# A change to a kernel

A Trainium2 kernel in raw Bass. Each change is traced through the code before it is run; then its result is given, and at the end why.

## The inputs

From the reference program:

~~~python
kernel_name = 'mk_xattn_ffn_d1_seqx_r8_0faba2'
~~~

The reference program's inputs, by name, type and shape:

~~~text
x: float32 [128, 64, 128]
ctx_1024: float32 [128, 64, 128]
L0_ffn_gate_w: float32 [8, 128]
L0_ffn_beta: float32 [8]
L0_ffn_gate_proj_w: float32 [8, 128, 256]
L0_ffn_up_proj_w: float32 [8, 128, 256]
L0_ffn_down_proj_w: float32 [8, 256, 128]
L0_ffn_shared_gate_w: float32 [1, 128, 256]
L0_ffn_shared_up_w: float32 [1, 128, 256]
L0_ffn_shared_down_w: float32 [1, 256, 128]
~~~

## The kernel

This version passes the check below. Parts that the changes do not touch are left out, as marked.

~~~python
from contextlib import ExitStack
import concourse.bass as bass
from concourse import mybir
F32 = mybir.dt.float32
BF16 = mybir.dt.bfloat16
U32 = mybir.dt.uint32
I32 = mybir.dt.int32
ALU = mybir.AluOpType
ACT = mybir.ActivationFunctionType
AX_X = mybir.AxisListType.X
P = 128
EPS = 1e-5
MASKED = -1e30
def pair_path(E):
    path = []
    for a in range(E - 1):
        row = [(a, b) for b in range(a + 1, E)]
        path += row if a % 2 == 0 else row[::-1]
    return path
def build(nc, x, ctx_in, ctx_cols, gate_w, beta, gate_proj, up_proj, down_proj, shared_gate, shared_up,
          shared_down, out, sorted_rows):
    B, T, D = x.shape
    E, _, M = gate_proj.shape
    N = B * T
    MC = M // P
    K = 2
    GT = 4
    GN = GT * P
    NB = GN // T
    G = N // GN
    SCALE = float(D) ** -0.5
    ID, IDX, WT = D, D + 1, D + 1 + K
    ROW = D + 1 + 2 * K
    path = pair_path(E)
    Q = len(path)
    STRIDE = 32
    STEP = STRIDE * P
    WINDOW = P + STEP
    LT = Q - 1
    LEFT = P + STEP + Q
    LAST = P + STRIDE * N - STEP
    assert Q < STRIDE and LEFT + LT * STEP < LAST
    SLOTS = N // P
    FULL = -(-(N - Q * (P - 1)) // P)
    EXTRAS = Q - 1
    PAIRS = SLOTS + (EXTRAS + 1) // 2
    NO_TOKEN = 1 << 24
    CODE = 64.0
    WN = 2 * M
    FILL = 4
    DN = MC * D
    assert T == 64 and D == P and M == 2 * P and E == 8
    fresh, earlier = [None] * Q, [None] * Q
    for j in range(1, Q):
        fresh[j] = next(e for e in path[j] if e not in path[j - 1])
        earlier[j] = max((q for q in range(j) if fresh[j] in path[q]), default=None)
    x_rows = x.rearrange("b s d -> (b s) d").rearrange("(g t p) d -> g p t d", g=G, t=GT)
    out_flat = out.rearrange("b s d -> (b s) d")
    out_rows = out_flat.rearrange("(g t p) d -> g p t d", g=G, t=GT)
    ctx_rows = ctx_in.rearrange("b s d -> (b s) d").rearrange("(g t p) d -> g p t d", g=G, t=GT)
    with ExitStack() as ctx:
        def sb(name, shape, dt=F32):
            return ctx.enter_context(nc.sbuf_tensor(name, shape, dt))
        def sem(name):
            return ctx.enter_context(nc.semaphore("s_" + name))
        ident = sb("ident", [P, P])
        ident_bf = sb("ident_bf", [P, P], BF16)
        steps_bf = sb("steps_bf", [P, P], BF16)
        before_bf = sb("before_bf", [P, P], BF16)
        last_row = sb("last_row", [P, P])
        mask = sb("mask", [P, GT, P], BF16)
        expert_64 = sb("expert_64", [P, E])
        pair_e = sb("pair_e", [P, 2, Q])
        pair_64 = sb("pair_64", [P, 2, Q])
        pair_code = sb("pair_code", [P, Q])
        list_start = sb("list_start", [P, Q])
        slot_start = sb("slot_start", [P, 1])
        left_row = sb("left_row", [P, LT])
        ones_q = sb("ones_q", [P, 2 * Q])
        fresh_e = sb("fresh_e", [P, Q])
        padding = sb("padding", [P, FILL, ROW])
        beta_all = sb("beta_all", [P, E])
        WARM = 16
        warm = sb("warm", [P, GN], BF16)
        W = sb("W", [P, E * WN])
        W_down = sb("W_down", [P, E * DN])
        shared_gu = sb("shared_gu", [P, 2, M])
        shared_dn = sb("shared_dn", [P, MC, D])
        router = sb("router", [E, D])
        router_T = sb("router_T", [D, E])
        RX, RC, RR, RG, RT = 5, 4, 7, 4, 4
        x_sb = sb("x_sb", [P, RX, GT, D])
        c_sb = sb("c_sb", [P, RC, GT, D])
        c_T = sb("c_T", [D, RC, GN])
        stats = sb("stats", [P, 2, GT, 6])
        moments = sb("moments", [P, 2, GT, 2])
        minus_half = sb("minus_half", [P, GT])
        var_eps = sb("var_eps", [P, 2, GT])
        rstd = sb("rstd", [P, 2, 2, GT])
        shift = sb("shift", [P, 2, 2, GT])
        xn = sb("xn", [P, GT, D])
        xn_T = sb("xn_T", [D, GN])
        neg_max = sb("neg_max", [P, GT])
        probs = sb("probs", [P, GT, P])
        row_sum = sb("row_sum", [P, GT])
        inv_sum = sb("inv_sum", [P, GT])
        probs_T = sb("probs_T", [P, GT, P])
        x2 = sb("x2", [P, RG, GT, D])
        rows = sb("rows", [P, RR, GT, ROW])
        xn2_T = sb("xn2_T", [D, RT, GN])
        biased = sb("biased", [P, GT, E])
        top8 = sb("top8", [P, GT, 8])
        top_index = sb("top_index", [P, GT, 8], U32)
        code = sb("code", [P, GT])
        tanh_l = sb("tanh_l", [P, GT, E])
        sigmoid = sb("sigmoid", [P, GT, E])
        is_chosen = sb("is_chosen", [P, GT, K, E])
        picked = sb("picked", [P, GT, K, E])
        chosen = sb("chosen", [P, GT, Q], BF16)
        list_next = sb("list_next", [P, Q])
        rank = sb("rank", [P, GT, Q])
        slot = sb("slot", [P, RR, GT], I32)
        silu_g = sb("silu_g", [P, MC, GN])
        hid = sb("hid", [P, 2, MC, GN])
        acc = sb("acc", [P, 2, GT, D])
        count_i = sb("count_i", [P, Q], I32)
        whole_i = sb("whole_i", [P, Q], I32)
# ... lines 128 to 151 left out
        extra_e = sb("extra_e", [P, Q])
        extra_row = sb("extra_row", [P, Q], I32)
        extra_f = sb("extra_f", [P, Q])
        extra_at = sb("extra_at", [P, Q], I32)
        NR, AHEAD, TX, TW, NO, NL = 16, 6, 3, 8, 8, 4
        tile_in = sb("tile_in", [P, NR, ROW])
        left_in = sb("left_in", [P, NL, ROW])
        tile_T = sb("tile_T", [D, TX, 2, P])
        W_slot = sb("W_slot", [P, TX, 2, WN])
        t_match = sb("t_match", [P, TW, 2, K])
        t_weight = sb("t_weight", [P, TW, 2])
        t_silu = sb("t_silu", [P, 2 * M])
        t_hid = sb("t_hid", [P, 2, 2 * M])
        t_part = sb("t_part", [P, 2, D])
        t_out = sb("t_out", [P, NO, D])
        extra_sum = sb("extra_sum", [P, (SLOTS - FULL) * D])
        gu_pair = [ctx.enter_context(nc.psum_tensor(f"gu_pair{i}", [P, 2, 512], F32)) for i in range(2)]
        high = [ctx.enter_context(nc.psum_tensor(f"bank{i}", [P, 512], F32)) for i in range(4, 8)]
        banks = [gu_pair[i // 2][:, i % 2] for i in range(4)] + [b[:, :] for b in high]
        A, C, O, X, G0, U0, G1, Y = banks
        L = O[:, 0:GT * E]
        R = O[:, P:P + GT * Q]
        gate_up_pair, tile_pair, Y_pair = ((A, C), (O, X)), (G0, U0), (G1, Y)
        XP = (EXTRAS + 1) // 2
        TILES = SLOTS + EXTRAS
        def slot_of(i):
            return i if i < FULL else i - XP if i >= FULL + XP else None
        def extras_of(i):
            return [] if slot_of(i) is not None else [j for j in range(2 * (i - FULL), 2 * (i - FULL) + 2) if j < EXTRAS]
        def tiles_of(i):
            if i < FULL:
                return [i]
            return [FULL + j for j in extras_of(i)] or [slot_of(i) + EXTRAS]
        def passes(i):
            if slot_of(i) is not None:
                return [(0, None), (0, None)]
            return [(h, j + 1) for h, j in enumerate(extras_of(i))]
        def pair_of(q):
            return q if q < FULL else q + XP
        def weights_at(i):
            return (i if i < FULL + XP else i + (FULL + XP) % 2) % TW
        def weighed_with(i):
            q = slot_of(i)
            if q is None:
                return [i]
            if (q if q < FULL else q - FULL) % 2:
                return []
            return [i, i + 1] if slot_of(i + 1) is not None and q + 1 < SLOTS else [i]
        def outs_until(i):
            return tiles_of(i)[-1] + 1
        s_const, s_pairs, s_fresh, s_warm, s_warm_up = sem("const"), sem("pairs"), sem("fresh"), sem("warm"), sem("warm_up")
        s_list_start = sem("list_start")
        s_x_in = [sem(f"x_in{i}") for i in range(RX)]
        s_c_in = [sem(f"c_in{i}") for i in range(RC)]
        s_cT_in = [sem(f"cT_in{i}") for i in range(RC)]
        s_shared_in, s_shared_dn_in, s_gate_up_in, s_down_in = (
            sem("shared_in"), sem("shared_dn_in"), sem("gate_up_in"), sem("down_in"))
# ... lines 209 to 215 left out
        s_normal = [sem(f"normal{n}") for n in range(3)]
        s_xn_transposed, s_xn_T, s_scores = sem("xn_transposed"), sem("xn_T"), sem("scores")
        s_row_max, s_exp, s_inv_sum = sem("row_max"), sem("exp"), sem("inv_sum")
        s_probs_transposed, s_probs_T, s_attended, s_x2 = (
            sem("probs_transposed"), sem("probs_T"), sem("attended"), sem("x2"))
        s_token_number = sem("token_number")
        s_xn2_transposed, s_xn2_T = sem("xn2_transposed"), sem("xn2_T")
# ... lines 223 to 225 left out
        s_is_chosen, s_picked, s_weights = sem("is_chosen"), sem("picked"), sem("weights")
        s_rank_mm, s_rank, s_list_next, s_slot = sem("rank_mm"), sem("rank"), sem("list_next"), sem("slot")
        s_scattered = [sem(f"scattered{i}") for i in range(RR)]
        s_gate = [sem(f"gate{m}") for m in range(MC)]
# ... lines 230 to 240 left out
        s_t_in = [sem(f"t_in{i}") for i in range(NR)]
        s_t_transposed, s_tile_T, s_t_match, s_t_weight = sem("t_transposed"), sem("tile_T"), sem("t_match"), sem("t_weight")
        s_W_slot, s_first_tile_T = sem("W_slot"), sem("first_tile_T")
        s_t_gate, s_t_up, s_t_silu, s_t_hid = sem("t_gate"), sem("t_up"), sem("t_silu"), sem("t_hid")
        s_t_down, s_t_part, s_t_out = sem("t_down"), sem("t_part"), sem("t_out")
        s_t_added = [sem(f"t_added{i}") for i in range(NR)]
        CONSTS = 18
        PAIR_STEPS, FRESH_STEPS = 14, 9
        CLEAR = 3
        def scatters(g):
            return 16 * GT * (g // RR + 1)
        def sync_program(e):
            def load_x(g):
                if g >= RX:
                    e.wait_ge(s_x2, g - RX + 1)
                e.dma_start(x_sb[:, g % RX], x_rows[g]).then_inc(s_x_in[g % RX], 16)
            def load_c(g):
                if g >= RC:
                    e.wait_ge(s_attended, g - RC + 1)
                e.dma_start(c_T[:, g % RC], ctx_cols[:, g * GN:(g + 1) * GN]).then_inc(s_cT_in[g % RC], 16)
                e.dma_start(c_sb[:, g % RC], ctx_rows[g]).then_inc(s_c_in[g % RC], 16)
            def store(g):
                e.wait_ge(s_summed, g + 1)
                e.dma_start(out_rows[g], acc[:, g % 2]).then_inc(s_stored[g % 2], 16)
            def store_left(j):
                e.wait_ge(s_left_in[j % NL], 16 * (j // NL + 1))
                e.dma_start(left_rows(j), left_in[:, j % NL]).then_inc(s_left_out[j % NL], 16)
            def load_tile(n):
                if n == 0:
                    for g in range(G - RR, G):
                        e.wait_ge(s_scattered[g % RR], scatters(g))
                if n == FULL:
                    for j in range(LT - NL, LT):
                        e.wait_ge(s_left_out[j % NL], 16 * (j // NL + 1))
                if n >= NR:
                    m = n - NR
                    if FULL <= m < FULL + EXTRAS:
                        i = FULL + (m - FULL) // 2
                        e.wait_ge(s_t_transposed, i + 1)
                        e.wait_ge(s_t_weight, i + 1)
                    else:
# ... lines 282 to 284 left out
            def load_rows(n):
# ... lines 286 to 289 left out
                upto = next(end for end in (FULL, FULL + EXTRAS, TILES) if n < end)
                m = min(4, upto - n)
                if n < FULL:
                    where = slot_row[0:1, n:n + m]
# ... lines 294 to 349 left out
        def left_rows(j):
            return sorted_rows[bass.DynSlice(LEFT + j * STEP, P, STRIDE), :]
        def gpsimd_program(e):
            imprecise = dict(allow_small_or_imprecise_dtypes=True)
            def powers(g, n):
                e.wait_ge(s_var_eps[n], g + 1)
                if g >= 2:
                    e.wait_ge(s_normal[n], g - 1)
                    if n == 0:
                        e.wait_ge(s_normal[2], g - 1)
                e.tensor_tensor(rstd[:, n, g % 2], var_eps[:, n], minus_half[:], ALU.pow).then_inc(s_rstd[n], 1)
            def normalise_x(g):
                e.wait_ge(s_rstd[0], g + 1)
                if g:
                    e.wait_ge(s_xn_transposed, g)
                for i in range(GT // 2):
                    r = e.tensor_scalar(xn[:, i], x_sb[:, g % RX, i], moments[:, 0, i, 0:1],
                                        rstd[:, 0, g % 2, i:i + 1], ALU.subtract, ALU.mult)
                r.then_inc(s_normal[0], 1)
            def token_numbers(g):
                if g >= RR:
                    e.wait_ge(s_scattered[g % RR], scatters(g - RR))
                e.iota(rows[:, g % RR, :, ID:ID + 1].bitcast(I32), pattern=[[P, GT], [0, 1]], base=g * GN,
                       channel_multiplier=1).then_inc(s_token_number, 1)
            def sigmoids(g):
                e.wait_ge(s_tanh, g + 1)
                if g:
                    e.wait_ge(s_picked, g)
                e.tensor_scalar(sigmoid[:, :, :], tanh_l[:, :, :], 0.5, 0.5, ALU.mult, ALU.add).then_inc(s_sigmoid, 1)
            def pick(g):
                e.wait_ge(s_is_chosen, g + 1)
                e.wait_ge(s_sigmoid, g + 1)
                if g:
                    e.wait_ge(s_weights, g)
                e.tensor_tensor(picked[:, :, :, :], is_chosen[:, :, :, :],
                                sigmoid[:, :, :].rearrange("p t (a e) -> p t a e", a=1).broadcast_to([P, GT, K, E]),
                                ALU.mult).then_inc(s_picked, 1)
            def scatter(g):
                if g == 0:
                    e.wait_ge(s_none_out, 48)
                e.wait_ge(s_slot, g + 1)
                e.wait_ge(s_weights, g + 1)
                e.wait_ge(s_index, g + 1)
                e.wait_ge(s_normal[1], g + 1)
                e.wait_ge(s_token_number, g + 1)
                for i in range(GT):
                    e.indirect_dma_start(
                        sorted_rows, bass.IndirectOffsetOnAxis(ap=slot[:, g % RR, i:i + 1], axis=0),
                        rows[:, g % RR, i, :], None).then_inc(s_scattered[g % RR], 16)
            def gather_left(j):
                if j == 0:
                    e.wait_ge(s_left_index, 1)
                    for g in range(G - RR, G):
                        e.wait_ge(s_scattered[g % RR], scatters(g))
                if j >= NL:
                    e.wait_ge(s_left_out[j % NL], 16 * (j // NL))
                e.indirect_dma_start(
                    left_in[:, j % NL], None, sorted_rows[0:WINDOW, :],
                    bass.IndirectOffsetOnAxis(ap=left_index[:, j:j + 1], axis=0)).then_inc(s_left_in[j % NL], 16)
            def numbers(s_done, before, *sequences):
                steps = before
                for where, values in sequences:
                    at = 0
                    while at < Q:
# ... lines 414 to 418 left out
                        if steps:
                            e.wait_ge(s_done, steps)
                        e.iota(where[:, at:at + n], pattern=[[step, n]], base=values[at], channel_multiplier=0,
                               **imprecise).then_inc(s_done, 1)
                        steps += 1
# ... lines 424 to 426 left out
            def pair_numbers():
                steps = numbers(s_pairs, 0, (pair_e[:, 0], [a for a, _ in path]), (pair_e[:, 1], [b for _, b in path]))
                assert steps == PAIR_STEPS, steps
            def fresh_numbers():
                steps = numbers(s_fresh, 0, (fresh_e[:, :], [0] + [f + int(CODE) for f in fresh[1:]]))
                assert steps == FRESH_STEPS, steps
            def add_to_out(q):
                i = q if q < FULL else q + XP
                e.wait_ge(s_t_out, outs_until(i))
                if q == 0:
                    e.wait_ge(s_stored[0], 16 * G // 2)
                    e.wait_ge(s_stored[1], 16 * G // 2)
                e.indirect_dma_start(
                    out_flat, bass.IndirectOffsetOnAxis(ap=tile_in[:, tiles_of(i)[0] % NR, ID:ID + 1].bitcast(I32), axis=0),
                    t_out[:, q % NO], None, bounds_check=N - 1, oob_is_err=False, compute_op=ALU.add
                ).then_inc(s_t_added[q % NR], 16)
            e.memset(ident[:], 0.0).then_inc(s_const, 1)
            e.wait_ge(s_const, 1)
            e.affine_select(out=ident[:], in_=ident[:], compare_op=ALU.not_equal, fill=1.0,
                            base=0, pattern=[[-1, P]], channel_multiplier=1).then_inc(s_const, 1)
            e.wait_ge(s_const, 2)
            e.tensor_copy(ident_bf[:], ident[:]).then_inc(s_const, 1)
            e.wait_ge(s_const, 3)
            e.memset(steps_bf[:], float(STRIDE)).then_inc(s_const, 1)
            e.wait_ge(s_const, 4)
            e.affine_select(out=before_bf[:], in_=steps_bf[:], compare_op=ALU.is_gt, fill=0.0,
                            base=0, pattern=[[1, P]], channel_multiplier=-1).then_inc(s_const, 1)
            e.wait_ge(s_const, 5)
            e.memset(mask[:], 0.0).then_inc(s_const, 1)
            e.wait_ge(s_const, 6)
            e.affine_select(out=mask[:], in_=mask[:], compare_op=ALU.is_ge, fill=MASKED, base=0,
                            pattern=[[0, GT], [-1, P]], channel_multiplier=1).then_inc(s_const, 1)
            e.wait_ge(s_const, 7)
            e.memset(mask[T:P, :, 0:T], MASKED).then_inc(s_const, 1)
            e.wait_ge(s_const, 8)
            e.memset(minus_half[:], -0.5).then_inc(s_const, 1)
            e.wait_ge(s_const, 9)
            powers(0, 0)
            normalise_x(0)
            e.memset(padding[:, :, :], 0.0).then_inc(s_const, 1)
            e.wait_ge(s_const, 10)
            e.memset(padding[:, :, ID:ID + 1].bitcast(I32), NO_TOKEN).then_inc(s_const, 1)
            e.wait_ge(s_const, 11)
            e.iota(expert_64[:], pattern=[[1, E]], base=int(CODE), channel_multiplier=0, **imprecise).then_inc(s_const, 1)
            e.wait_ge(s_const, 12)
            def more_consts():
                e.iota(list_start[:], pattern=[[1, Q]], base=P, channel_multiplier=0, **imprecise).then_inc(s_const, 1)
                e.wait_ge(s_const, 13)
                e.iota(slot_start[:], pattern=[[0, 1]], base=0, channel_multiplier=STEP, **imprecise).then_inc(s_const, 1)
                e.wait_ge(s_const, 14)
                e.iota(left_row[:], pattern=[[STEP, LT]], base=0, channel_multiplier=STRIDE, **imprecise).then_inc(s_const, 1)
                e.wait_ge(s_const, 15)
                e.memset(ones_q[:], 1.0).then_inc(s_const, 1)
                e.wait_ge(s_const, 16)
                e.memset(last_row[:], 0.0).then_inc(s_const, 1)
                e.wait_ge(s_const, 17)
                e.affine_select(out=last_row[:], in_=last_row[:], compare_op=ALU.not_equal, fill=1.0,
                                base=1 - P, pattern=[[0, P]], channel_multiplier=1).then_inc(s_const, 1)
                e.wait_ge(s_const, CONSTS)
            for it in range(G + 5):
# ... lines 487 to 511 left out
        def scalar_program(e):
            def normalise(g):
                e.wait_ge(s_shift[1], g + 1)
                if g >= RR:
                    e.wait_ge(s_scattered[g % RR], scatters(g - RR))
                for i in range(GT):
                    r = e.activation(rows[:, g % RR, i, 0:D], x2[:, g % RG, i], ACT.Identity,
                                     bias=shift[:, 1, g % 2, i:i + 1], scale=rstd[:, 1, g % 2, i:i + 1])
                r.then_inc(s_normal[1], 1)
            def shift_x(g):
                e.wait_ge(s_shift[0], g + 1)
                if g:
                    e.wait_ge(s_xn_transposed, g)
                for i in range(GT // 2, GT):
                    r = e.activation(xn[:, i], x_sb[:, g % RX, i], ACT.Identity,
                                     bias=shift[:, 0, g % 2, i:i + 1], scale=rstd[:, 0, g % 2, i:i + 1])
                r.then_inc(s_normal[2], 1)
            def copy_xn_T(g):
                e.wait_ge(s_xn_transposed, g + 1)
                if g:
                    e.wait_ge(s_scores, g)
                e.activation(xn_T[:], A, ACT.Copy, scale=SCALE).then_inc(s_xn_T, 1)
            def exponentials(g):
                S = A.rearrange("p (t k) -> p t k", t=GT)
                e.wait_ge(s_row_max, g + 1)
                if g:
                    e.wait_ge(s_probs_transposed, g)
                    e.wait_ge(s_inv_sum, g)
                for i in range(GT):
                    r = e.activation(probs[:, i], S[:, i], ACT.Exp, bias=neg_max[:, i:i + 1],
                                     accum_out=row_sum[:, i:i + 1])
                r.then_inc(s_exp, 1)
            def copy_probs_T(g):
                e.wait_ge(s_probs_transposed, g + 1)
                if g:
                    e.wait_ge(s_attended, g)
                r = e.activation(probs_T[:, :, :].rearrange("p t k -> p (t k)"), C, ACT.Copy)
                r.then_inc(s_probs_T, 1)
            def copy_xn2_T(g):
                e.wait_ge(s_xn2_transposed, g + 1)
                if g >= RT:
                    e.wait_ge(s_logits, g - RT + 1)
                    e.wait_ge(s_up[0], g - RT + 1)
                    e.wait_ge(s_up[1], g - RT + 1)
                e.activation(xn2_T[:, g % RT], X, ACT.Copy).then_inc(s_xn2_T, 1)
            def tanh_logits(g):
                e.wait_ge(s_biased, g + 1)
                if g:
                    e.wait_ge(s_sigmoid, g)
                e.activation(tanh_l[:, :, :], L.rearrange("p (t e) -> p t e", t=GT), ACT.Tanh, scale=0.5).then_inc(s_tanh, 1)
            def silu_gates(g):
                e.wait_ge(s_gate[0], g + 1)
                e.wait_ge(s_gate[1], g + 1)
                if g:
                    e.wait_ge(s_hid[0], g)
                    e.wait_ge(s_hid[1], g)
                e.activation(silu_g[:, 0], G0, ACT.Silu)
                e.activation(silu_g[:, 1], G1, ACT.Silu).then_inc(s_silu, 1)
            def copy_first_tile_T(i):
                e.wait_ge(s_t_transposed, i + 1)
                e.activation(tile_T[:, i, 0], tile_pair[i][:, 0:P], ACT.Copy).then_inc(s_first_tile_T, 1)
            def load_slot_experts(q):
                n = min(4, SLOTS - q)
                _, e_of = nc.values_load_multi_w_load_instructions(
                    slot_pair[0:1, q:q + n, :].rearrange("p n k -> p (n k)"), [mybir.EngineType.Activation], min_val=0, max_val=E - 1,
                    skip_runtime_bounds_check_because="the table holds numbers of experts")
                for j in range(n):
                    experts[q + j] = e_of[j * K:(j + 1) * K]
            def copy_W(q):
                if q == 0:
                    e.wait_ge(s_slot_pair, 1)
                    e.wait_ge(s_gate_up_in, 32)
                if q not in experts:
                    load_slot_experts(q)
                if q >= TX:
                    e.wait_ge(s_t_up, pair_of(q - TX) + 1)
                for h in range(K):
                    r = e.activation(W_slot[:, q % TX, h], W[:, bass.ds(experts[q][h] * WN, WN)], ACT.Copy)
                r.then_inc(s_W_slot, 1)
            experts = {}
            def silu(i):
                n = len(passes(i))
                e.wait_ge(s_t_gate, i + 1)
                if i:
                    e.wait_ge(s_t_hid, i)
                e.activation(t_silu[:, 0:n * M], gate_up_pair[i % 2][0][:, 0:n * M], ACT.Silu).then_inc(s_t_silu, 1)
# ... lines 598 to 622 left out
        def vector_program(e):
            def statistics(g, n):
# ... lines 625 to 627 left out
                else:
                    src = x2[:, g % RG]
                    e.wait_ge(s_x2, g + 1)
                if g:
                    e.wait_ge(s_moments[n], g)
# ... lines 633 to 636 left out
                if g:
                    e.wait_ge(s_shift[n], g)
                    if n == 0:
                        e.wait_ge(s_normal[0], g)
                for i in range(GT):
                    r = e.bn_aggr(moments[:, n, i], stats[:, n, i])
                r.then_inc(s_moments[n], 1)
            def variances(g, n):
                statistics(g, n)
                e.wait_ge(s_moments[n], g + 1)
                if g:
                    e.wait_ge(s_rstd[n], g)
                e.tensor_scalar(var_eps[:, n], moments[:, n, :, 1], EPS, None, ALU.add).then_inc(s_var_eps[n], 1)
            def shifts(g, n):
                e.wait_ge(s_rstd[n], g + 1)
                if g >= 2:
                    e.wait_ge(s_normal[(2, 1)[n]], g - 1)
                e.scalar_tensor_tensor(out=shift[:, n, g % 2], in0=moments[:, n, :, 0], scalar=-1.0, in1=rstd[:, n, g % 2],
                                       op0=ALU.mult, op1=ALU.mult).then_inc(s_shift[n], 1)
            def row_max(g):
                S = A.rearrange("p (t k) -> p t k", t=GT)
                e.wait_ge(s_scores, g + 1)
                if g:
                    e.wait_ge(s_exp, g)
                e.tensor_reduce(neg_max[:], S, AX_X, ALU.max, negate=True).then_inc(s_row_max, 1)
            def inverse_sums(g):
                e.wait_ge(s_exp, g + 1)
                if g:
                    e.wait_ge(s_x2, g)
                e.reciprocal(inv_sum[:], row_sum[:]).then_inc(s_inv_sum, 1)
            def residual(g):
                e.wait_ge(s_attended, g + 1)
                e.wait_ge(s_inv_sum, g + 1)
                if g >= RG:
                    e.wait_ge(s_summed, g - RG + 1)
                    e.wait_ge(s_normal[1], g - RG + 1)
                for i in range(GT):
                    r = e.scalar_tensor_tensor(out=x2[:, g % RG, i], in0=O[:, i * D:(i + 1) * D],
                                               scalar=inv_sum[:, i:i + 1], in1=x_sb[:, g % RX, i],
                                               op0=ALU.mult, op1=ALU.add)
                r.then_inc(s_x2, 1)
            def bias_logits(g):
                e.wait_ge(s_logits, g + 1)
                if g == 0:
                    e.wait_ge(s_beta_in, 16)
                else:
                    e.wait_ge(s_top_index, g)
                e.tensor_tensor(biased[:, :, :], L.rearrange("p (t e) -> p t e", t=GT),
                                beta_all[:, :].rearrange("p (a e) -> p a e", a=1).broadcast_to([P, GT, E]),
                                ALU.add).then_inc(s_biased, 1)
            def choose(g):
                e.wait_ge(s_biased, g + 1)
                for i in range(GT):
                    r = e.max(top8[:, i], biased[:, i])
                r.then_inc(s_top8, 1)
                e.wait_ge(s_top8, g + 1)
                if g:
                    e.wait_ge(s_index, g)
# ... lines 695 to 711 left out
                if g:
                    e.wait_ge(s_rank_mm, g)
                    e.wait_ge(s_list_next, g)
                    e.wait_ge(s_rank, g)
                e.tensor_tensor(chosen[:, :, :],
                                pair_code[:, :].rearrange("p (a q) -> p a q", a=1).broadcast_to([P, GT, Q]),
                                code[:, :].rearrange("p (t a) -> p t a", a=1).broadcast_to([P, GT, Q]),
                                ALU.is_equal).then_inc(s_one_hot, 1)
            def weights(g):
                e.wait_ge(s_picked, g + 1)
                if g >= RR:
                    e.wait_ge(s_scattered[g % RR], scatters(g - RR))
                e.tensor_reduce(rows[:, g % RR, :, WT:WT + K], picked[:, :, :, :], AX_X, ALU.add).then_inc(s_weights, 1)
            def slots(g):
                Rt = R.rearrange("p (t q) -> p t q", t=GT)
                e.wait_ge(s_rank_mm, g + 1)
                e.scalar_tensor_tensor(out=list_next[:], in0=chosen[:, GT - 1], scalar=float(STRIDE), in1=Rt[:, GT - 1],
                                       op0=ALU.mult, op1=ALU.add).then_inc(s_list_next, 1)
                e.tensor_tensor(rank[:, :, :], chosen[:, :, :], Rt, ALU.mult).then_inc(s_rank, 1)
                e.wait_ge(s_rank, g + 1)
                if g >= RR:
                    e.wait_ge(s_scattered[g % RR], scatters(g - RR))
                with nc.allow_low_precision(reason="one of the numbers added is not zero, and all are whole"):
                    e.tensor_reduce(slot[:, g % RR], rank[:, :, :], AX_X, ALU.add).then_inc(s_slot, 1)
            def hidden(g, m):
                e.wait_ge(s_silu, g + 1)
                e.wait_ge(s_up[m], g + 1)
                if g >= 2:
                    e.wait_ge(s_down, g - 1)
                e.tensor_tensor(hid[:, g % 2, m], silu_g[:, m], (U0, G0)[m], ALU.mult).then_inc(s_hid[m], 1)
            def sum_up(g):
                e.wait_ge(s_down, g + 1)
                if g >= 2:
                    e.wait_ge(s_stored[g % 2], 16 * (g // 2))
                e.tensor_tensor(acc[:, g % 2].rearrange("p t d -> p (t d)"), Y,
                                x2[:, g % RG].rearrange("p t d -> p (t d)"), ALU.add).then_inc(s_summed, 1)
            def pair_tables():
                e.wait_ge(s_pairs, PAIR_STEPS)
# ... lines 750 to 791 left out
            def slot_tables():
                t = X[:, P:P + 3 * SLOTS].rearrange("p (n s) -> p n s", n=3)
                e.wait_ge(s_table_T, 1)
                e.tensor_scalar(slot_row[:], t[0:1, 2], float(P), None, ALU.add).then_inc(s_slot_row, 1)
                for k in range(K):
                    r = e.tensor_scalar(slot_pair[:, :, k], t[0:1, k], float(path[0][k]), None, ALU.add)
                r.then_inc(s_slot_pair, 1)
                for k in range(K):
                    r = e.tensor_scalar(slot_e[:, k], t[:, k], CODE + path[0][k], None, ALU.add)
                r.then_inc(s_slot_e, 1)
            def left_table():
# ... lines 803 to 806 left out
                e.tensor_tensor(left_past[:, :, :],
                                left_row[:, :].rearrange("p (j a) -> p j a", a=1).broadcast_to([P, LT, Q]),
                                left_until[:, :].rearrange("p (a q) -> p a q", a=1).broadcast_to([P, LT, Q]),
                                ALU.is_ge).then_inc(s_left, 1)
                e.wait_ge(s_left, 4)
                e.tensor_tensor(left_step[:, 0:Q - 1], left_base[:, 1:Q], left_base[:, 0:Q - 1], ALU.subtract).then_inc(s_left, 1)
# ... lines 813 to 823 left out
            def extra_table():
# ... lines 825 to 841 left out
                e.tensor_scalar(extra_at[:, 1:Q], extra_f[:, 1:Q], -float(FULL), float(SLOTS - FULL - 1), ALU.add,
                                ALU.min).then_inc(s_extra_at, 1)
                e.wait_ge(s_extra, 7)
                e.wait_ge(s_fresh, FRESH_STEPS)
                e.tensor_tensor(extra_e[:, 1:Q], begun[:, 0, 1:Q], fresh_e[:, 1:Q], ALU.mult).then_inc(s_extra, 1)
            def copy_tile_T(i):
                n = len(tiles_of(i))
                e.wait_ge(s_t_transposed, i + 1)
                if i >= TX:
                    e.wait_ge(s_t_up, i - TX + 1)
                e.tensor_copy(tile_T[:, i % TX, 0:n].rearrange("p h n -> p (h n)"), tile_pair[i % 2][:, 0:n * P]).then_inc(s_tile_T, 1)
            def tile_weights(i):
# ... lines 854 to 881 left out
                n = len(passes(i))
                for h, (tile, extra) in enumerate(passes(i)):
                    row = tile_in[:, tiles[tile] % NR]
                    e.scalar_tensor_tensor(out=t_match[:, at, h], in0=row[:, IDX:IDX + K], scalar=extra_e[:, extra:extra + 1],
# ... lines 886 to 890 left out
            def tile_hidden(i):
                n = len(passes(i))
                e.wait_ge(s_t_silu, i + 1)
                e.wait_ge(s_t_up, i + 1)
                if i >= 2:
                    e.wait_ge(s_t_down, i - 1)
                e.tensor_tensor(t_hid[:, i % 2, 0:n * M], t_silu[:, 0:n * M], gate_up_pair[i % 2][1][:, 0:n * M],
                                ALU.mult).then_inc(s_t_hid, 1)
            def clear_sums(k):
                part = (SLOTS - FULL) * D // CLEAR
                e.memset(extra_sum[:, k * part:(k + 1) * part], 0.0).then_inc(s_cleared, 1)
            def tile_out(i):
                y, q, w = Y_pair[i % 2], slot_of(i), weights_at(i)
                e.wait_ge(s_t_weight, i + 1)
                if q is None:
                    for h, j in enumerate(extras_of(i)):
                        if j % 4 == 0:
                            if j == 0:
                                e.wait_ge(s_extra_at, 1)
                            _, v = nc.values_load_multi_w_load_instructions(
                                extra_at[0:1, j + 1:min(j + 5, Q)], [mybir.EngineType.DVE], min_val=0, max_val=SLOTS - FULL - 1,
                                skip_runtime_bounds_check_because="the table holds numbers of slots from FULL on")
                            at.update(zip(range(j, j + 4), v))
# ... lines 914 to 984 left out
                    tile_out(i - 1)
                if i == NL:
                    extra_table()
                if NL < i <= NL + CLEAR:
                    clear_sums(i - NL - 1)
        def tensor_program(e):
            experts = {}
            def transpose_xn(g):
                e.wait_ge(s_normal[0], g + 1)
                e.wait_ge(s_normal[2], g + 1)
                if g:
                    e.wait_ge(s_exp, g)
                for i in range(GT):
                    r = e.transpose(A[:, i * P:(i + 1) * P], xn[:, i], ident[:])
                r.then_inc(s_xn_transposed, 1)
            def score(g):
                if g == 0:
                    e.wait_ge(s_const, 8)
                e.wait_ge(s_xn_T, g + 1)
                e.wait_ge(s_cT_in[g % RC], 16 * (g // RC + 1))
                e.matmul(A, ident_bf[:], mask[:, :, :].rearrange("p t k -> p (t k)"),
                         start=True, stop=False, skip_group_check=True)
                for i in range(GT):
                    s = slice(i * P, (i + 1) * P)
                    r = e.matmul(A[:, s], xn_T[:, s], c_T[:, g % RC, s], start=False, stop=True, skip_group_check=True)
                r.then_inc(s_scores, 1)
            def transpose_probs(g):
                e.wait_ge(s_exp, g + 1)
                if g:
                    e.wait_ge(s_probs_T, g)
                for i in range(GT):
                    r = e.transpose(C[:, i * P:(i + 1) * P], probs[:, i], ident[:])
                r.then_inc(s_probs_transposed, 1)
            def attend(g):
                e.wait_ge(s_probs_T, g + 1)
                e.wait_ge(s_c_in[g % RC], 16 * (g // RC + 1))
                if g:
                    e.wait_ge(s_x2, g)
                if g >= 2:
                    e.wait_ge(s_rank, g - 1)
                for i in range(GT):
                    r = e.matmul(O[:, i * D:(i + 1) * D], probs_T[:, i], c_sb[:, g % RC, i], start=True, stop=True)
                r.then_inc(s_attended, 1)
            def transpose_xn2(g):
                e.wait_ge(s_normal[1], g + 1)
                if g == 0:
                    e.wait_ge(s_router_T, 1)
                else:
                    e.wait_ge(s_xn2_T, g)
                for i in range(GT):
                    r = e.transpose(X[:, i * P:(i + 1) * P], rows[:, g % RR, i, 0:D], ident[:])
                r.then_inc(s_xn2_transposed, 1)
            def route(g):
                e.wait_ge(s_xn2_T, g + 1)
                e.wait_ge(s_x2, min(g + 2, G))
                if g:
                    e.wait_ge(s_rank, g)
                for i in range(GT):
                    r = e.matmul(L[:, i * E:(i + 1) * E], xn2_T[:, g % RT, i * P:(i + 1) * P], router_T[:],
                                 start=True, stop=True, skip_group_check=True)
                r.then_inc(s_logits, 1)
            def ranks(g):
                e.wait_ge(s_one_hot, g + 1)
                e.wait_ge(s_tanh, g + 1)
                if g == 0:
                    e.wait_ge(s_list_start, 4)
                else:
                    e.wait_ge(s_list_next, g)
                e.matmul(R, before_bf[:], chosen[:, :, :].rearrange("p t q -> p (t q)"), start=True, stop=False,
                         skip_group_check=True)
                for j in range(GT - 1):
                    e.matmul(R[:, (j + 1) * Q:].rearrange("p (t q) -> p t q", q=Q), steps_bf[:],
                             chosen[:, j:j + 1].broadcast_to([P, GT - 1 - j, Q]), start=False, stop=False,
                             skip_group_check=True)
                e.matmul(R.rearrange("p (t q) -> p t q", q=Q), last_row[:],
                         list_next[:, :].rearrange("p (a q) -> p a q", a=1).broadcast_to([P, GT, Q]),
                         start=False, stop=True, skip_group_check=True).then_inc(s_rank_mm, 1)
            def shared_gate_mm(g, m):
                e.wait_ge(s_xn2_T, g + 1)
                if g == 0:
                    e.wait_ge(s_shared_in, 32)
                    e.wait_ge(s_warm_up, 1)
                elif m == 0:
                    e.wait_ge(s_hid[1], g)
                else:
                    e.wait_ge(s_silu, g)
                e.matmul((G0, G1)[m], shared_gu[:, 0, m * P:(m + 1) * P], xn2_T[:, g % RT], start=True,
                         stop=True).then_inc(s_gate[m], 1)
            def shared_up_mm(g, m):
                if m == 0:
                    if g:
                        e.wait_ge(s_hid[0], g)
                else:
                    e.wait_ge(s_silu, g + 1)
                e.matmul((U0, G0)[m], shared_gu[:, 1, m * P:(m + 1) * P], xn2_T[:, g % RT], start=True,
                         stop=True).then_inc(s_up[m], 1)
            def shared_down_mm(g):
                e.wait_ge(s_hid[0], g + 1)
                e.wait_ge(s_hid[1], g + 1)
                if g == 0:
                    e.wait_ge(s_shared_dn_in, 16)
                else:
                    e.wait_ge(s_summed, g)
                for i in range(GT):
                    for m in range(MC):
                        r = e.matmul(Y[:, i * D:(i + 1) * D], hid[:, g % 2, m, i * P:(i + 1) * P], shared_dn[:, m],
                                     start=(m == 0), stop=(m == MC - 1), skip_group_check=True)
                r.then_inc(s_down, 1)
            def list_ends():
                e.wait_ge(s_list_next, G)
                e.wait_ge(s_xn2_T, G)
                e.matmul(X[:, 0:Q], last_row[:], list_next[:], start=True, stop=True).then_inc(s_ends, 1)
            def spread_table():
                e.wait_ge(s_table, 14)
                for c in range(3):
                    r = e.matmul(X[:, P + c * SLOTS:P + (c + 1) * SLOTS], table[:, c:c + 1].broadcast_to([P, P]),
                                 ident[:, 0:SLOTS], start=True, stop=True, skip_group_check=True)
                r.then_inc(s_table_T, 1)
            def transpose_tile(i):
# ... lines 1104 to 1110 left out
                else:
                    e.wait_ge(s_tile_T, i - 3)
                for h, n in enumerate(tiles):
                    r = e.transpose(tile_pair[i % 2][:, h * P:(h + 1) * P], tile_in[:, n % NR, 0:D], ident[:])
                r.then_inc(s_t_transposed, 1)
            def load_experts(q):
                _, e_of = nc.values_load_multi_w_load_instructions(
                    slot_pair[0:1, q:q + 2, :].rearrange("p n k -> p (n k)"), [mybir.EngineType.PE], min_val=0, max_val=E - 1,
                    skip_runtime_bounds_check_because="the table holds numbers of experts")
                experts[q], experts[q + 1] = e_of[0:K], e_of[K:2 * K]
            def gate_up(i):
# ... lines 1122 to 1125 left out
                elif i == 1:
                    e.wait_ge(s_rank, G)
                    e.wait_ge(s_slot_e, 1)
                else:
# ... lines 1130 to 1134 left out
                if slot_of(i) is not None:
                    e.wait_ge(s_W_slot, slot_of(i) + 1)
                for n, (bank, s_done) in enumerate(zip(gate_up_pair[i % 2], (s_t_gate, s_t_up))):
                    for h, (tile, extra) in enumerate(passes(i)):
                        for m in range(MC):
                            c = (h * MC + m) * P
# ... lines 1141 to 1143 left out
                            else:
                                w = W[:, fresh[extra] * WN + at:fresh[extra] * WN + at + P]
                            r = e.matmul(bank[:, c:c + P], w, tile_T[:, i % TX, tile], start=True, stop=True,
                                         skip_group_check=True)
                    r.then_inc(s_done, 1)
                q = slot_of(i + 1)
                if q is not None and q < SLOTS and q not in experts:
                    load_experts(q)
            def tile_down(i):
# ... lines 1153 to 1158 left out
                else:
                    e.wait_ge(s_t_out, outs_until(i - 2))
                for h, (_, extra) in enumerate(passes(i)):
                    y = Y_pair[i % 2][:, h * D:(h + 1) * D]
                    for m in range(MC):
# ... lines 1164 to 1168 left out
                        r = e.matmul(y, t_hid[:, i % 2, c:c + P], w, start=(m == 0), stop=(m == MC - 1),
                                     skip_group_check=True)
                r.then_inc(s_t_down, 1)
            e.wait_ge(s_warm, 1)
            for _ in range(WARM):
                r = e.matmul(G1, warm[:, 0:P], warm[:], start=True, stop=True)
            r.then_inc(s_warm_up, 1)
            e.wait_ge(s_router_in, 16)
            e.wait_ge(s_const, 2)
            e.transpose(X[:, 0:E], router[:], ident[0:E, 0:E]).then_inc(s_router_transposed, 1)
            for it in range(G + 5):
                if 4 <= it < G + 4:
# ... lines 1181 to 1209 left out
            for _ in range(WARM // 2):
                e.matmul(C, warm[:, 0:P], warm[:], start=True, stop=True)
            transpose_tile(0)
            transpose_tile(1)
# ... lines 1214 to 1222 left out
        def _(e):
            sync_program(e)
        @block.gpsimd
        def _(e):
            gpsimd_program(e)
        @block.scalar
        def _(e):
            scalar_program(e)
        @block.vector
        def _(e):
            vector_program(e)
        @block.tensor
        def _(e):
            tensor_program(e)
_INS = ["x", "ctx_1024", "L0_ffn_gate_w", "L0_ffn_beta", "L0_ffn_gate_proj_w", "L0_ffn_up_proj_w", "L0_ffn_down_proj_w",
        "L0_ffn_shared_gate_w", "L0_ffn_shared_up_w", "L0_ffn_shared_down_w"]
def kernel(**inputs):
    import numpy as np
    import concourse.bacc as bacc
    from concourse.bass_utils import run_bass_kernel_spmd
    nc = bacc.Bacc("TRN2", target_bir_lowering=False, num_devices=1)
    arrays, args = {}, []
    for name in _INS:
        a = np.ascontiguousarray(inputs[name])
        arrays[name] = a
        args.append(nc.dram_tensor(name, a.shape, mybir.dt.from_np(a.dtype), kind="ExternalInput").ap())
        if name == "ctx_1024":
            t = np.ascontiguousarray(a.reshape(-1, a.shape[-1]).T)
            arrays["ctx_cols"] = t
            args.append(nc.dram_tensor("ctx_cols", t.shape, mybir.dt.from_np(t.dtype), kind="ExternalInput").ap())
    shape = inputs["x"].shape
    args.append(nc.dram_tensor("out", shape, F32, kind="ExternalOutput").ap())
    N, (E, D) = shape[0] * shape[1], inputs["L0_ffn_gate_w"].shape
    args.append(nc.dram_tensor("sorted_rows", (128 + 32 * N, D + 5), F32).ap())
# ... lines 1257 to 1259 left out
~~~

## The check

Each version is built for the chip and then run in the instruction-level simulator with its race detector on. The run must end, and the outputs must be finite and agree with the reference within bounds. A version can fail by a data race, a semaphore race, a deadlock, NaN or inf, wrong values, a read of memory that it has not written, or a refusal by the build. The simulator fills memory that was never written with NaN and refuses most reads of bytes that still belong to an earlier tile.

## Change 1, to the kernel above

~~~diff
--- before.py
+++ after.py
@@ -57,7 +57,7 @@
     x_rows = x.rearrange("b s d -> (b s) d").rearrange("(g t p) d -> g p t d", g=G, t=GT)
     out_flat = out.rearrange("b s d -> (b s) d")
     out_rows = out_flat.rearrange("(g t p) d -> g p t d", g=G, t=GT)
-    ctx_rows = ctx_in.rearrange("b s d -> (b s) d").rearrange("(g t p) d -> g p t d", g=G, t=GT)
+    ctx_rows = ctx_in.rearrange("(g c m) k d -> g c k m d", g=G, c=2)
     with ExitStack() as ctx:
         def sb(name, shape, dt=F32):
             return ctx.enter_context(nc.sbuf_tensor(name, shape, dt))
@@ -68,7 +68,7 @@
         steps_bf = sb("steps_bf", [P, P], BF16)
         before_bf = sb("before_bf", [P, P], BF16)
         last_row = sb("last_row", [P, P])
-        mask = sb("mask", [P, GT, P], BF16)
+        mask = sb("mask", [P, GT, T], BF16)
         expert_64 = sb("expert_64", [P, E])
         pair_e = sb("pair_e", [P, 2, Q])
         pair_64 = sb("pair_64", [P, 2, Q])
@@ -101,10 +101,10 @@
         xn = sb("xn", [P, GT, D])
         xn_T = sb("xn_T", [D, GN])
         neg_max = sb("neg_max", [P, GT])
-        probs = sb("probs", [P, GT, P])
+        probs = sb("probs", [P, GT // 2, 2, T])
         row_sum = sb("row_sum", [P, GT])
         inv_sum = sb("inv_sum", [P, GT])
-        probs_T = sb("probs_T", [P, GT, P])
+        probs_T = sb("probs_T", [P, GT // 2, P])
         x2 = sb("x2", [P, RG, GT, D])
         rows = sb("rows", [P, RR, GT, ROW])
         xn2_T = sb("xn2_T", [D, RT, GN])
@@ -169,8 +169,10 @@
         high = [ctx.enter_context(nc.psum_tensor(f"bank{i}", [P, 512], F32)) for i in range(4, 8)]
         banks = [gu_pair[i // 2][:, i % 2] for i in range(4)] + [b[:, :] for b in high]
         A, C, O, X, G0, U0, G1, Y = banks
-        L = O[:, 0:GT * E]
-        R = O[:, P:P + GT * Q]
+        scores = A[:, 0:GT * T]
+        attended = [half[:, c * 2 * D:(c + 1) * 2 * D] for c, half in enumerate((O, C))]
+        L = O[:, 2 * P:2 * P + GT * E]
+        R = O[:, 3 * P:3 * P + GT * Q]
         gate_up_pair, tile_pair, Y_pair = ((A, C), (O, X)), (G0, U0), (G1, Y)
         XP = (EXTRAS + 1) // 2
         TILES = SLOTS + EXTRAS
@@ -258,7 +260,8 @@
                 if g >= RC:
                     e.wait_ge(s_attended, g - RC + 1)
                 e.dma_start(c_T[:, g % RC], ctx_cols[:, g * GN:(g + 1) * GN]).then_inc(s_cT_in[g % RC], 16)
-                e.dma_start(c_sb[:, g % RC], ctx_rows[g]).then_inc(s_c_in[g % RC], 16)
+                for c in range(2):
+                    e.dma_start(c_sb[c * T:(c + 1) * T, g % RC], ctx_rows[g, c]).then_inc(s_c_in[g % RC], 16)
             def store(g):
                 e.wait_ge(s_summed, g + 1)
                 e.dma_start(out_rows[g], acc[:, g % 2]).then_inc(s_stored[g % 2], 16)
@@ -454,10 +457,10 @@
             e.wait_ge(s_const, 5)
             e.memset(mask[:], 0.0).then_inc(s_const, 1)
             e.wait_ge(s_const, 6)
-            e.affine_select(out=mask[:], in_=mask[:], compare_op=ALU.is_ge, fill=MASKED, base=0,
-                            pattern=[[0, GT], [-1, P]], channel_multiplier=1).then_inc(s_const, 1)
-            e.wait_ge(s_const, 7)
-            e.memset(mask[T:P, :, 0:T], MASKED).then_inc(s_const, 1)
+            e.affine_select(out=mask[0:T], in_=mask[0:T], compare_op=ALU.is_ge, fill=MASKED, base=0,
+                            pattern=[[0, GT], [-1, T]], channel_multiplier=1).then_inc(s_const, 1)
+            e.affine_select(out=mask[T:P], in_=mask[T:P], compare_op=ALU.is_ge, fill=MASKED, base=0,
+                            pattern=[[0, GT], [-1, T]], channel_multiplier=1).then_inc(s_const, 1)
             e.wait_ge(s_const, 8)
             e.memset(minus_half[:], -0.5).then_inc(s_const, 1)
             e.wait_ge(s_const, 9)
@@ -532,20 +535,20 @@
                     e.wait_ge(s_scores, g)
                 e.activation(xn_T[:], A, ACT.Copy, scale=SCALE).then_inc(s_xn_T, 1)
             def exponentials(g):
-                S = A.rearrange("p (t k) -> p t k", t=GT)
+                S = scores.rearrange("p (t k) -> p t k", t=GT)
                 e.wait_ge(s_row_max, g + 1)
                 if g:
                     e.wait_ge(s_probs_transposed, g)
                     e.wait_ge(s_inv_sum, g)
                 for i in range(GT):
-                    r = e.activation(probs[:, i], S[:, i], ACT.Exp, bias=neg_max[:, i:i + 1],
+                    r = e.activation(probs[:, i % 2, i // 2], S[:, i], ACT.Exp, bias=neg_max[:, i:i + 1],
                                      accum_out=row_sum[:, i:i + 1])
                 r.then_inc(s_exp, 1)
             def copy_probs_T(g):
                 e.wait_ge(s_probs_transposed, g + 1)
                 if g:
                     e.wait_ge(s_attended, g)
-                r = e.activation(probs_T[:, :, :].rearrange("p t k -> p (t k)"), C, ACT.Copy)
+                r = e.activation(probs_T[:, :, :].rearrange("p n k -> p (n k)"), C[:, 0:GT * T], ACT.Copy)
                 r.then_inc(s_probs_T, 1)
             def copy_xn2_T(g):
                 e.wait_ge(s_xn2_transposed, g + 1)
@@ -654,7 +657,7 @@
                 e.scalar_tensor_tensor(out=shift[:, n, g % 2], in0=moments[:, n, :, 0], scalar=-1.0, in1=rstd[:, n, g % 2],
                                        op0=ALU.mult, op1=ALU.mult).then_inc(s_shift[n], 1)
             def row_max(g):
-                S = A.rearrange("p (t k) -> p t k", t=GT)
+                S = scores.rearrange("p (t k) -> p t k", t=GT)
                 e.wait_ge(s_scores, g + 1)
                 if g:
                     e.wait_ge(s_exp, g)
@@ -671,7 +674,7 @@
                     e.wait_ge(s_summed, g - RG + 1)
                     e.wait_ge(s_normal[1], g - RG + 1)
                 for i in range(GT):
-                    r = e.scalar_tensor_tensor(out=x2[:, g % RG, i], in0=O[:, i * D:(i + 1) * D],
+                    r = e.scalar_tensor_tensor(out=x2[:, g % RG, i], in0=attended[i // 2][:, i % 2 * D:(i % 2 + 1) * D],
                                                scalar=inv_sum[:, i:i + 1], in1=x_sb[:, g % RX, i],
                                                op0=ALU.mult, op1=ALU.add)
                 r.then_inc(s_x2, 1)
@@ -1002,28 +1005,33 @@
                     e.wait_ge(s_const, 8)
                 e.wait_ge(s_xn_T, g + 1)
                 e.wait_ge(s_cT_in[g % RC], 16 * (g // RC + 1))
-                e.matmul(A, ident_bf[:], mask[:, :, :].rearrange("p t k -> p (t k)"),
+                e.matmul(scores, ident_bf[:], mask[:, :, :].rearrange("p t k -> p (t k)"),
                          start=True, stop=False, skip_group_check=True)
                 for i in range(GT):
-                    s = slice(i * P, (i + 1) * P)
-                    r = e.matmul(A[:, s], xn_T[:, s], c_T[:, g % RC, s], start=False, stop=True, skip_group_check=True)
+                    for b in range(2):
+                        s = slice((2 * i + b) * T, (2 * i + b + 1) * T)
+                        r = e.matmul(scores[b * T:(b + 1) * T, i * T:(i + 1) * T], xn_T[:, s], c_T[:, g % RC, s],
+                                     start=False, stop=True, skip_group_check=True)
                 r.then_inc(s_scores, 1)
             def transpose_probs(g):
                 e.wait_ge(s_exp, g + 1)
                 if g:
                     e.wait_ge(s_probs_T, g)
-                for i in range(GT):
-                    r = e.transpose(C[:, i * P:(i + 1) * P], probs[:, i], ident[:])
+                for n in range(GT // 2):
+                    r = e.transpose(C[:, n * P:(n + 1) * P], probs[:, n].rearrange("p t k -> p (t k)"), ident[:])
                 r.then_inc(s_probs_transposed, 1)
             def attend(g):
                 e.wait_ge(s_probs_T, g + 1)
-                e.wait_ge(s_c_in[g % RC], 16 * (g // RC + 1))
+                e.wait_ge(s_c_in[g % RC], 32 * (g // RC + 1))
                 if g:
                     e.wait_ge(s_x2, g)
-                if g >= 2:
-                    e.wait_ge(s_rank, g - 1)
-                for i in range(GT):
-                    r = e.matmul(O[:, i * D:(i + 1) * D], probs_T[:, i], c_sb[:, g % RC, i], start=True, stop=True)
+                for n in range(GT // 2):
+                    for b in range(2):
+                        for c in range(2):
+                            half = slice(c * T, (c + 1) * T)
+                            r = e.matmul(attended[c][b * T:(b + 1) * T, n * D:(n + 1) * D],
+                                         probs_T[half, n, b * T:(b + 1) * T], c_sb[half, g % RC, 2 * n + b],
+                                         start=True, stop=True, skip_group_check=True)
                 r.then_inc(s_attended, 1)
             def transpose_xn2(g):
                 e.wait_ge(s_normal[1], g + 1)
@@ -1036,7 +1044,6 @@
                 r.then_inc(s_xn2_transposed, 1)
             def route(g):
                 e.wait_ge(s_xn2_T, g + 1)
-                e.wait_ge(s_x2, min(g + 2, G))
                 if g:
                     e.wait_ge(s_rank, g)
                 for i in range(GT):
~~~

### Trace

1. Hunks in order.
- `ctx_rows` becomes `g c k m d`, with batch = 8g + 4c + m.
- `mask` becomes [P,4,64], `probs` [P,2,2,64], `probs_T` [P,2,128].
- PSUM: `scores` = A[:,0:256]; `attended[0]` = O[:,0:256]; `attended[1]` = C[:,256:512]; L moves to O[:,256:288], R to O[:,384:496] (Q = 28).
- `load_c`: two DMAs on `s_c_in`, one per partition half.
- Mask built by two `affine_select`s.
- `exponentials`, `copy_probs_T`, `row_max`, `residual`: new views.
- `score`: 8 matmuls of 64×64.
- `transpose_probs`: 2 transposes.
- `attend`: waits 32 per load, loses the `s_rank` wait, 8 matmuls.
- `route`: loses `wait_ge(s_x2, min(g + 2, G))`.

2. Constants. Before: select (7), wait 7, memset (8). After: two selects give 7 and 8, on disjoint halves, both after `wait_ge(s_const, 6)`, and `wait_ge(s_const, 8)` needs both. `CONSTS = 18` still holds. With the channel counted from the operand's first partition, each half keeps p − k ≥ 0, causal within its batch. The Trainium skill does not say how `affine_select` counts channels on `mask[T:P]`. That stays open as a question of values only.

3. Context loads. `c_sb[c*64+k, slot, m]` = batch 8g+4c+m, key k. The two halves fill all 128 partitions. Slot g%4 gains 32 per group: g=0 waits 32, g=4 waits 64. The next load of that slot waits `s_attended ≥ g−RC+1`, so no later increment fills the count early.

4. Indices. Score: tile i, partition half b is batch 2i+b. `s` selects the same 64 columns of `xn_T` and `c_T`, and the output starts at partition b·64. The mask matmul with `start=True` writes all of `scores` first, so the eight `start=False` matmuls accumulate onto it. `probs[:, n, t]` holds tile i = 2t+n. After transposing, `probs_T[c*64+k, n, p]` is tile 2c+n. Attend output (c, n, b) is tile 2c+n, half b, so batch 4c+2n+b; `c_sb[half, ., 2*n+b]` is batch 4c+2n+b. These agree. `residual` tile i reads `attended[i//2]` at column block i%2, so c = i//2 and n = i%2, also consistent. `copy_probs_T` reads C[:,0:256], exactly what the two transposes write.

5. Operands in `attend`. Both SBUF operands start at partition c·64, and the output starts at b·64. Row tile 0 writes bank O and row tile 64 writes bank C. The Trainium skill, "PSUM — Partial Sum Buffer", forbids two row tiles writing one bank at once; the split over O and C respects this. Every matmul is a whole group, so the clearing of written-bits costs no partial sum within `attend`.

6. Bank C now has a VectorE reader. That same skill entry states that two engines on one bank and quadrant at once collide, even at disjoint columns. C is touched by:
- PE `transpose_probs` (writes 0:256),
- ScalarE `copy_probs_T` (reads 0:256),
- PE `attend` (writes 256:512),
- VectorE `residual` (reads 256:512, all partitions, tiles 2 and 3).

Is `residual(g)` ordered against `transpose_probs(g+1)`? The latter waits `s_exp ≥ g+2` and `s_probs_T ≥ g+1`. The chain, for g=0:
- `exponentials(1)` waits `s_row_max ≥ 2`, `s_probs_transposed ≥ 1`, `s_inv_sum ≥ 1`.
- `inverse_sums(0)` has no `s_x2` wait, and in general `inverse_sums(g)` waits `s_x2 ≥ g`, which is `residual(g−1)` only.
- `copy_probs_T(g)` waits `s_attended ≥ g`, nothing from VectorE.

The one remaining route is `row_max(g+1)` standing after `residual(g)` on the VectorE queue. The main loops are not printed, so that order is unknown. No printed wait names `s_x2 ≥ g+1` before `transpose_probs(g+1)`. `copy_probs_T(g+1)` waits `s_probs_transposed ≥ g+2` and `s_attended ≥ g+1`, so it inherits the same gap: a ScalarE read of C against a VectorE read of C. In the passing code `residual` touched only O, so nothing had to cover this pair.

7. Removed wait in `route`. `route(g)` writes L in bank O. It now waits only `s_xn2_T ≥ g+1` and `s_rank ≥ g`. `s_xn2_T ≥ g+1` comes through `transpose_xn2(g)`, `normalise(g)`, `shifts(g,1)` and `statistics(g,1)`, which waits `s_x2 ≥ g+1`: this covers `residual(g)`. `residual(g+1)` reads O[:,0:256] and waits `s_attended ≥ g+2`, `s_inv_sum ≥ g+2`, and for g+1 ≥ 4 `s_summed` and `s_normal[1]` of group g−3. None involves `route(g)`. For g=0, `route(0)` waits only `s_xn2_T ≥ 1`, and `residual(1)` waits `s_attended ≥ 2` and `s_inv_sum ≥ 2`. The removed line demanded `s_x2 ≥ 2` there, precisely `residual(1)`, which shows that `attend(1)` is issued before `route(0)` on PE; the opposite order would have hung the passing code. An indirect order would need `shifts(0,1)` behind `residual(1)` on VectorE, and the explicit wait in the passing code suggests that order was not there. The bytes are now disjoint (0:256 against 256:288), but the bank and quadrants are the same: a PE write against a VectorE read with no printed order. Middle trip g=5: `s_rank ≥ 5` is `slots(4)`, which may or may not stand behind `residual(6)` in the unprinted loop. Last trip g=G−1: covered by `s_xn2_T ≥ G`.

8. Removed wait in `attend`. `wait_ge(s_rank, g - 1)` held `attend(g)` until `slots(g−2)` had read R, and through `ranks`' wait on `s_tanh` until `tanh_logits(g−2)` and `bias_logits(g−2)` had read L. Now `attend(2)` waits `s_probs_T ≥ 3`, `s_c_in[2] ≥ 32`, `s_x2 ≥ 2`. `route(0)` follows `attend(1)`, so `slots(0)` reads bank O in the same stretch in which `attend(2)` may write O[:,0:256]. `residual(1)` is what releases `attend(2)`, and no printed wait puts `slots(0)` before it. This is a second unordered pair in bank O. A side effect also deserves a test: could `attend`'s `start=True` clear bits under the `ranks` group? The matmuls of `ranks(g)` are issued together, and the skill states that matmuls start and complete in program order, so no `attend` matmul falls between them.

9. With `attend` free of `s_rank`, the chain from `tanh_logits` (ScalarE, L) through `attend` to `residual` (VectorE, O[:,0:256]) rests on `ranks`' wait on `s_tanh`. Reads against reads on one bank count as a collision.

10. Hangs and space. Waits were only removed, apart from the count of 32, which the two DMAs meet. SBUF use shrinks, and all PSUM slices stay inside 512 columns (R ends at 496).

11. Weighing. Indices, semaphore counts and operand placement hold, and nothing printed points to a refusal by the build. The change treats disjoint columns as enough and drops the waits that kept engines apart on bank O, while adding a VectorE reader to bank C with no guard. First met is likely `residual(0)` against `transpose_probs(1)` or `copy_probs_T(1)` on C, then `route(0)` against `residual(1)` on O, then `attend(2)` against the reader of R. The channel base of the mask is only a possible fault of values. The forecast is a PSUM bank conflict reported as a data race.

Verdict before the run: it fails with a data race (chance of passing: 12 in 100).

### Result

The version failed with a data race.

~~~text
PsumBankConflict: PSUM bank conflict (core 0): PE WRITE(gu_pair0) and the earlier DVE READ(gu_pair0) both use PSUM bank 1, partitions 0-31, and nothing orders them: the earlier instruction is DVE instruction #39 and engine PE is only synchronized with DVE instructions through #34.
Prior Instruction I-4170 : DVE TensorScalarPtr out=[dt.float32@x2_set+384:[[2048, 128], [1, 128]]] in=[dt.float32@gu_pair0_set+896:[[1024, 128], [1, 128]], dt.float32@inv_sum_set+3:[[4, 128], [1, 1]], dt.float32@x_sb_set+384:[[2560, 128], [1, 128]]] op0=AluOpType.mult reverse0=False op1=AluOpType.add reverse1=False apply_transpose=False is_tensor_scalar_addr=False is_scalar_tensor_tensor=True is_tensor_tensor_scan=False negate_second_output=False  update:S[s_x2]++1
Current Instruction I-7428 :  PE Matmult wait:S[s_probs_T]>=1 out=[dt.float32@gu_pair0_set+512:[[1024, 128], [1, 128]]] in=[dt.float32@ident_set:[[128, 128], [1, 128]], dt.float32@probs_set:[[256, 128], [1, 128]]] start_tensor_calc=True stop_tensor_calc=True is_transpose=True tile_size=(128, 128) tile_position=(0, 0) 
~~~

## Trying a fix

Step 6 found it: I-7428 is `transpose_probs(1)` writing bank C, PSUM bank 1, and I-4170 is `residual(0)`, DVE #39, past the #34 known to PE. PE needs `s_x2` there; steps 7 and 8 name the same slip on bank O, so both dropped waits return.

~~~diff
--- before.py
+++ after.py
@@ -1018,4 +1018,5 @@
                 if g:
                     e.wait_ge(s_probs_T, g)
+                    e.wait_ge(s_x2, g)
                 for n in range(GT // 2):
                     r = e.transpose(C[:, n * P:(n + 1) * P], probs[:, n].rearrange("p t k -> p (t k)"), ident[:])
@@ -1024,4 +1025,6 @@
                 e.wait_ge(s_probs_T, g + 1)
                 e.wait_ge(s_c_in[g % RC], 32 * (g // RC + 1))
+                if g >= 2:
+                    e.wait_ge(s_rank, g - 1)
                 if g:
                     e.wait_ge(s_x2, g)
@@ -1045,4 +1048,5 @@
             def route(g):
                 e.wait_ge(s_xn2_T, g + 1)
+                e.wait_ge(s_x2, min(g + 2, G))
                 if g:
                     e.wait_ge(s_rank, g)
~~~

`residual(g-1)` now ends before `transpose_probs(g)` writes C, and `copy_probs_T(g)` inherits that order. Bank O regains the order of the passing kernel. The message shows `residual(0)` ahead of the transpose, so `attend(0)` stands earlier on PE and the first wait can be met. A hang remains possible from group 4 on, where `residual` also needs `s_summed` and the loop order is left out. The mask's channel base could still spoil values. Passing is more likely than not. Chance of passing: 73 in 100.

The patched version passed the check.

The run confirms that with the three hunks together the check finds no conflict on bank C or bank O and no hang; the patched version was not run on a chip. The patch cures the fault. It gives up the overlap of `transpose_probs(g)` with `residual(g-1)`, and the looser order of `attend` and `route` on bank O. No run tested a hunk alone, so the need for the two restored waits is not proven. The 64-wide blocks stay.

## Why change 1 failed

The rule comes from the Trainium skill, "PSUM — Partial Sum Buffer": two engines on one bank and quadrant at once collide, even at disjoint columns. On a chip an overlap raises a collision error and the reader mostly gets wrong data. Before the change `residual` read only O, and C had ScalarE as its sole printed reader in the group loop, which `s_probs_T` covered.

The trace in hindsight. The forecast was right. Step 6 decided it, and step 11 ranked its pair first. One claim in step 6 is false: the place of `row_max(g+1)` on the VectorE queue was not the one remaining route. `transpose_xn2(g)` ahead of `transpose_probs(g+1)` on the PE queue, or `normalise(g)` ahead of `exponentials(g+1)` on the ScalarE queue, would also have put `residual(g)` first; those loops are left out as well, and the message shows that no route existed for g = 0. Its list of what touches C also leaves out the later `gate_up` and `tile_hidden` and the `warm` matmuls into C after the group loop, which the message does not concern. Step 7 has a false claim of the same kind: `shifts(0,1)` behind `residual(1)` on VectorE was not the only indirect order, since `transpose_xn2(1)` ahead of `route(0)` on the PE queue would also have put `residual(1)` first. Steps 7, 8 and 9 rested partly on left-out loops, and step 7 inferred the PE order from the removed wait. Their bank O pairs are not in the message; the patched version restores both waits, so its pass does not show whether those pairs were real faults. The mask doubt of step 2 closes in the simulator only, since the patched version keeps both `affine_select`s.

To carry over. When a change moves a PSUM result into spare columns of another bank, list every engine that now touches that bank and find what orders each two engines that share a quadrant of it, by a wait or a chain of waits and queue order, including the next iteration's writer against this iteration's new reader. Disjoint columns in the same bank and quadrant give no protection.
